# Spacing of the preparation-phase SBUF buffers against the attention buffers that reuse the same bytes

A Trainium2 kernel in raw Bass, reviewed for correctness before it was run.

## The reference

~~~python
import numpy as np
import jax
import jax.numpy as jnp
def _softmax(x, axis=-1):
    return jax.nn.softmax(x, axis=axis)
def _gelu(x):
    return jax.nn.gelu(x, approximate=True)
def _silu(x):
    return jax.nn.silu(x)
def _sigmoid(x):
    return jax.nn.sigmoid(x)
def _layernorm(x, axis=-1, eps=1e-05):
    m = jnp.mean(x, axis=axis, keepdims=True)
    v = jnp.var(x, axis=axis, keepdims=True)
    return (x - m) / jnp.sqrt(v + eps)
def _scatter_add(tgt, idx, src, axis=0):
    return tgt.at[idx].add(src)
def _segment_sum(src, seg, n):
    return jax.ops.segment_sum(src, seg, n)
kernel_name = 'mk_hybrid_d1_jaxref_r8_5dcdee'
def setup_inputs(seed: int=0):
    np.random.seed(seed)
    _w = jnp.asarray
    def _L0_attn_a_setup():
        import jax, jax.numpy as jnp
        import numpy as np
        DIM = 128
        H = 16
        HD = DIM // H // 2
        LAMBDA_INIT = 0.8 - 0.6 * float(np.exp(-0.3 * 0))
        EPS = 1e-05
        def _rms_norm(x, w, eps):
            return x * jax.lax.rsqrt(jnp.mean(jnp.square(x), axis=-1, keepdims=True) + eps) * w
        key = jax.random.key(seed)
        ks = jax.random.split(key, 9)
        B, N = (4, 512)
        return {'x': jax.random.normal(ks[0], (B, N, DIM), jnp.float32), 'w_qkv': jax.random.normal(ks[1], (3 * DIM, DIM), jnp.float32) * 0.02, 'w_proj': jax.random.normal(ks[2], (DIM, DIM), jnp.float32) * 0.02, 'b_proj': jnp.zeros((DIM,), jnp.float32), 'lambda_q1': jax.random.normal(ks[3], (HD,), jnp.float32) * 0.1, 'lambda_k1': jax.random.normal(ks[4], (HD,), jnp.float32) * 0.1, 'lambda_q2': jax.random.normal(ks[5], (HD,), jnp.float32) * 0.1, 'lambda_k2': jax.random.normal(ks[6], (HD,), jnp.float32) * 0.1, 'sub_norm_w': jnp.ones((2 * HD,), jnp.float32)}
    _L0_attn_a_in = _L0_attn_a_setup()
    def _L0_attn_b_setup():
        import jax, jax.numpy as jnp
        import numpy as np
        HID = 128
        HEADS = 16
        HEAD_DIM = HID // HEADS
        key = jax.random.key(seed)
        ks = jax.random.split(key, 6)
        N, S = (4, 512)
        scale = 1.0 / np.sqrt(HID)
        return {'x': jax.random.normal(ks[0], (N, S, HID), dtype=jnp.float32), 'Wq': jax.random.normal(ks[1], (HID, HID), dtype=jnp.float32) * scale, 'Wk': jax.random.normal(ks[2], (HID, HID), dtype=jnp.float32) * scale, 'Wv': jax.random.normal(ks[3], (HID, HID), dtype=jnp.float32) * scale, 'Wo': jax.random.normal(ks[4], (HID, HID), dtype=jnp.float32) * scale, 'bo': jnp.zeros((HID,), dtype=jnp.float32)}
    _L0_attn_b_in = _L0_attn_b_setup()
    def _L0_ffn_setup():
        import jax, jax.numpy as jnp
        import numpy as np
        TOP_K = 8
        key = jax.random.key(seed)
        ks = jax.random.split(key, 6)
        B, S, D, F, E = (2, 128, 128, 64, 64)
        x = jax.random.normal(ks[0], (B, S, D), dtype=jnp.float32)
        centroids = jax.random.normal(ks[1], (E, D), dtype=jnp.float32) * 0.05
        expert_biases = jnp.zeros((E,), dtype=jnp.float32)
        Ws_up = jax.random.normal(ks[2], (D, F), dtype=jnp.float32) / np.sqrt(D)
        Ws_down = jax.random.normal(ks[3], (F, D), dtype=jnp.float32) / np.sqrt(F)
        W_up = jax.random.normal(ks[4], (E, D, F), dtype=jnp.float32) / np.sqrt(D)
        W_down = jax.random.normal(ks[5], (E, F, D), dtype=jnp.float32) / np.sqrt(F)
        return {'x': x, 'centroids': centroids, 'expert_biases': expert_biases, 'Ws_up': Ws_up, 'Ws_down': Ws_down, 'W_up': W_up, 'W_down': W_down}
    _L0_ffn_in = _L0_ffn_setup()
    _d = {'L0_attn_a_x': _L0_attn_a_in['x'], 'L0_attn_a_w_qkv': _L0_attn_a_in['w_qkv'], 'L0_attn_a_w_proj': _L0_attn_a_in['w_proj'], 'L0_attn_a_b_proj': _L0_attn_a_in['b_proj'], 'L0_attn_a_lambda_q1': _L0_attn_a_in['lambda_q1'], 'L0_attn_a_lambda_k1': _L0_attn_a_in['lambda_k1'], 'L0_attn_a_lambda_q2': _L0_attn_a_in['lambda_q2'], 'L0_attn_a_lambda_k2': _L0_attn_a_in['lambda_k2'], 'L0_attn_a_sub_norm_w': _L0_attn_a_in['sub_norm_w'], 'L0_attn_b_Wq': _L0_attn_b_in['Wq'], 'L0_attn_b_Wk': _L0_attn_b_in['Wk'], 'L0_attn_b_Wv': _L0_attn_b_in['Wv'], 'L0_attn_b_Wo': _L0_attn_b_in['Wo'], 'L0_attn_b_bo': _L0_attn_b_in['bo'], 'L0_ffn_centroids': _L0_ffn_in['centroids'], 'L0_ffn_expert_biases': _L0_ffn_in['expert_biases'], 'L0_ffn_Ws_up': _L0_ffn_in['Ws_up'], 'L0_ffn_Ws_down': _L0_ffn_in['Ws_down'], 'L0_ffn_W_up': _L0_ffn_in['W_up'], 'L0_ffn_W_down': _L0_ffn_in['W_down']}
    _x0 = _d['L0_attn_a_x']
    _d['L0_attn_a_x'] = jax.random.normal(jax.random.fold_in(jax.random.key(seed), 1), (2, 1024, 128), dtype=_x0.dtype)
    del _x0
    return _d
def reference(L0_attn_a_x, L0_attn_a_w_qkv, L0_attn_a_w_proj, L0_attn_a_b_proj, L0_attn_a_lambda_q1, L0_attn_a_lambda_k1, L0_attn_a_lambda_q2, L0_attn_a_lambda_k2, L0_attn_a_sub_norm_w, L0_attn_b_Wq, L0_attn_b_Wk, L0_attn_b_Wv, L0_attn_b_Wo, L0_attn_b_bo, L0_ffn_centroids, L0_ffn_expert_biases, L0_ffn_Ws_up, L0_ffn_Ws_down, L0_ffn_W_up, L0_ffn_W_down):
    def _L0_attn_a_ref(x, w_qkv, w_proj, b_proj, lambda_q1, lambda_k1, lambda_q2, lambda_k2, sub_norm_w):
        import jax, jax.numpy as jnp
        import numpy as np
        DIM = 128
        H = 16
        HD = DIM // H // 2
        LAMBDA_INIT = 0.8 - 0.6 * float(np.exp(-0.3 * 0))
        EPS = 1e-05
        def _rms_norm(x, w, eps):
            return x * jax.lax.rsqrt(jnp.mean(jnp.square(x), axis=-1, keepdims=True) + eps) * w
        B, N, C = x.shape
        scale = HD ** (-0.5)
        qkv = x @ w_qkv.T
        q, k, v = jnp.split(qkv, 3, axis=-1)
        q = q.reshape(B, N, H, 2, HD)
        k = k.reshape(B, N, H, 2, HD)
        v = v.reshape(B, N, H, 2 * HD)
        lam = jnp.exp(jnp.sum(lambda_q1 * lambda_k1)) - jnp.exp(jnp.sum(lambda_q2 * lambda_k2)) + LAMBDA_INIT
        def sdpa(qi, ki):
            s = jnp.einsum('bnhd,bmhd->bhnm', qi, ki) * scale
            p = jax.nn.softmax(s, axis=-1)
            return jnp.einsum('bhnm,bmhe->bhne', p, v)
        a1 = sdpa(q[:, :, :, 0], k[:, :, :, 0])
        a2 = sdpa(q[:, :, :, 1], k[:, :, :, 1])
        o = a1 - lam * a2
        o = _rms_norm(o, sub_norm_w, EPS) * (1.0 - LAMBDA_INIT)
        o = o.transpose(0, 2, 1, 3).reshape(B, N, C)
        return o @ w_proj.T + b_proj
    def _L0_attn_b_ref(x, Wq, Wk, Wv, Wo, bo):
        import jax, jax.numpy as jnp
        import numpy as np
        HID = 128
        HEADS = 16
        HEAD_DIM = HID // HEADS
        N, S, _ = x.shape
        q = (x @ Wq).reshape(N, S, HEADS, HEAD_DIM)
        k = (x @ Wk).reshape(N, S, HEADS, HEAD_DIM)
        v = (x @ Wv).reshape(N, S, HEADS, HEAD_DIM)
        q = jnp.swapaxes(q, 1, 2)
        k = jnp.swapaxes(k, 1, 2)
        v = jnp.swapaxes(v, 1, 2)
        energy = jnp.einsum('nahd,nbhd->nab', q, k)
        attention = jax.nn.softmax(energy / np.sqrt(HEAD_DIM), axis=2)
        out = jnp.einsum('nab,nbsd->nasd', attention, v)
        out = out.reshape(N, S, HID)
        return out @ Wo + bo
    def _L0_ffn_ref(x, centroids, expert_biases, Ws_up, Ws_down, W_up, W_down):
        import jax, jax.numpy as jnp
        import numpy as np
        TOP_K = 8
        B, S, D = x.shape
        E = centroids.shape[0]
        T = B * S
        xf = x.reshape(T, D)
        shared = jax.nn.silu(xf @ Ws_up) @ Ws_down
        aff = xf @ centroids.T
        biased = aff + expert_biases
        _, idx = jax.lax.top_k(biased, TOP_K)
        sel = jnp.take_along_axis(aff, idx, axis=1)
        w = jax.nn.sigmoid(sel)
        w = w / (jnp.sum(w, axis=-1, keepdims=True) + 1e-08)
        cw = jnp.zeros((T, E), dtype=x.dtype).at[jnp.arange(T)[:, None], idx].add(w)
        h = jax.nn.silu(jnp.einsum('td,edf->etf', xf, W_up))
        y = jnp.einsum('etf,efd->etd', h, W_down)
        routed = jnp.einsum('etd,te->td', y, cw)
        return (shared + routed).reshape(B, S, D)
    x = L0_attn_a_x
    x = x + _L0_attn_a_ref(_layernorm(x, axis=-1), L0_attn_a_w_qkv, L0_attn_a_w_proj, L0_attn_a_b_proj, L0_attn_a_lambda_q1, L0_attn_a_lambda_k1, L0_attn_a_lambda_q2, L0_attn_a_lambda_k2, L0_attn_a_sub_norm_w)
    x = x + _L0_ffn_ref(_layernorm(x, axis=-1), L0_ffn_centroids, L0_ffn_expert_biases, L0_ffn_Ws_up, L0_ffn_Ws_down, L0_ffn_W_up, L0_ffn_W_down)
    x = x + _L0_attn_b_ref(_layernorm(x, axis=-1), L0_attn_b_Wq, L0_attn_b_Wk, L0_attn_b_Wv, L0_attn_b_Wo, L0_attn_b_bo)
    x = x + _L0_ffn_ref(_layernorm(x, axis=-1), L0_ffn_centroids, L0_ffn_expert_biases, L0_ffn_Ws_up, L0_ffn_Ws_down, L0_ffn_W_up, L0_ffn_W_down)
    return x
_drawn_inputs = setup_inputs
def setup_inputs(seed=0):
    import zlib
    import numpy as np
    out = dict(_drawn_inputs(seed))
    spreads = {'L0_attn_a_b_proj': (0.0, 0.1),
     'L0_attn_a_sub_norm_w': (1.0, 0.2),
     'L0_attn_b_bo': (0.0, 0.1),
     'L0_ffn_expert_biases': (0.0, 0.1)}
    factors = {'L0_attn_a_lambda_q1': 8.0,
     'L0_attn_a_lambda_k1': 8.0,
     'L0_attn_a_lambda_q2': 8.0,
     'L0_attn_a_lambda_k2': 8.0}
    for name, (base, spread) in spreads.items():
        noise = np.random.default_rng([zlib.crc32(name.encode()), seed]).standard_normal(out[name].shape)
        drawn = base * np.exp(spread * noise) if base else spread * noise
        out[name] = jnp.asarray(drawn.astype(out[name].dtype))
    for name, factor in factors.items():
        out[name] = (out[name] * factor).astype(out[name].dtype)
    return out
~~~

## The kernel before

This version failed with a data race:

~~~text
RaceCondition: Single-core race (core 0)
WRITE(KB) without proper synchronization with prior op READ(RAWSU) which is Activation instruction #50, but this WRITE is only synchronized with Activation instructions through #49.
Prior Instruction I-1244 : ACT Activation out=[dt.float32r@WSUH_set:[[128, 128], [1, 128]]] in=[dt.float32@RAWSU_set:[[128, 128], [1, 128]], 0, 1, 0] func=ActivationFunctionType.Copy  update:S[w_hi]++1
Current Instruction I-826 :  PL Memset wait:S[st_w1]>=224 out=[dt.float32@KB_set:[[4096, 128], [1, 4096]]] mode=Const constant=0  update:S[kb_zeroed]++1
~~~

Parts that the change does not touch are left out, as marked.

~~~python
from contextlib import ExitStack
import numpy as np
import concourse.bass as bass
from concourse import mybir
F32 = mybir.dt.float32
F32R = mybir.dt.float32r
BF16 = mybir.dt.bfloat16
ALU = mybir.AluOpType
ACT = mybir.ActivationFunctionType
AX_X = mybir.AxisListType.X
P = 128
BATCH, SEQ, DIM = 2, 1024, 128
NT = BATCH * SEQ // P
TB = SEQ // P
TOK = BATCH * SEQ
BANK = 512
NCH = TOK // BANK
LN_EPS = 1e-5
HEADS_A = 16
HD_A = DIM // HEADS_A // 2
SUBS = 2 * HEADS_A
R = 4
GPB = SUBS // R
NG = BATCH * GPB
VD = 2 * HD_A
SCALE_A = HD_A ** -0.5
LAMBDA_INIT = 0.8 - 0.6 * float(np.exp(-0.3 * 0))
EPS_A = 1e-5
Q_SLOTS = (0, 0, 0, 1, 2, 1)
K_SLOTS = (2, 1, 0, 0, 0, 1)
SHIFT_ROW = HD_A * len(Q_SLOTS)
STRIP = 32
STACK_WRITES = 16 * 2 * (len(Q_SLOTS) + 1)
QPG = 2 * TB
NQ = NG * QPG
LEAD = 20
BODY = 2 * QPG
HEAD_Q = 4
LOOPS = (NQ - BODY) // BODY
PRING = 4
HEADS_B = 16
HD_B = DIM // HEADS_B
SCALE_B = float(1.0 / np.sqrt(HD_B))
S0 = HEADS_B
S1 = SEQ // S0
E, F, TOPK = 64, 64, 8
PAIRS = E // 2
FULL = PAIRS // 2
WIDES = FULL + 1
LAG = 3
HPLACES = LAG + 1
ZSLOTS = 2
GSLOTS = 3
def max_pass_items():
    index = {}
    for g in range(-LEAD, NQ + 4):
        for key in quad_items(g):
            index[key] = len(index)
    return index
def quad_items(g):
    items = []
    if 0 <= g + LEAD < NQ:
        items.append(("max", g + LEAD, 0))
    if (g + 3) % QPG == 0 and 0 <= (g + 3) // QPG < NG:
        items.append(("shift", (g + 3) // QPG))
    if g >= 10 and (g - 10) % TB == 0 and (g - 10) // TB < 2 * NG:
        items.append(("out", (g - 10) // TB // 2, (g - 10) // TB % 2))
    if 0 <= g + LEAD < NQ:
        items.append(("max", g + LEAD, 1))
    return items
ITEM = max_pass_items()
ITEMS_PER_BODY = 2 * BODY + 2 + 4
def ring_order(names):
    return {n: i for i, n in enumerate(names)}
A_ITEM = ring_order(["wT"] + [("xT", c) for c in range(NCH)] + [("va", c) for c in range(NCH)] + ["centT"])
D_ITEM = ring_order([("qk", j, c) for c in range(NCH) for j in range(2)])
SIDE = {
    NQ - 28: [("rms_squares", 0), ("rms_sums", 0)], NQ - 26: [("rms_root", 0)], NQ - 25: [("rms_scale", 0)],
    NQ - 19: [("heads_T", 0)], NQ - 17: [("proj", 0), ("stats", ("f", 0))], NQ - 16: [("norm", ("f", 0))],
    NQ - 13: [("x_T", ("f", 0))], NQ - 10: [("affinity", 0)], NQ - 9: [("top", 0)], NQ - 8: [("sum", 0)], NQ - 4: [("gate_T", 0)],
    (0, 4): [("heads_T", 1)], (0, 6): [("proj", 1)], (0, 7): [("stats", ("f", 1))],
    (0, 9): [("norm", ("f", 1))], (0, 12): [("x_T", ("f", 1))], (0, 15): [("affinity", 1)], (0, 17): [("top", 1)],
    (0, 20): [("sum", 1)], (0, 24): [("rms_squares", 1)], (0, 25): [("rms_sums", 1), ("gate_T", 1)],
    (0, 27): [("rms_root", 1)], (0, 28): [("rms_scale", 1)],
}
for n in (1, 2, 4):
    SIDE.update({
        (n, 2): [("heads_T", n + 1)] if n < NCH else [],
        (n, 4): [("proj", n + 1)] if n < NCH else [],
        (n, 5): [("stats", ("f", n + 1))],
        (n, 7): [("norm", ("f", n + 1))],
        (n, 8): [("y_T", n - 1)],
        (n, 9): [("stats", ("b", n - 1))],
        (n, 11): [("x_T", ("f", n + 1)), ("norm", ("b", n - 1))],
        (n, 14): [("affinity", n + 1)], (n, 16): [("x_T", ("b", n - 1)), ("top", n + 1)],
        (n, 19): [("sum", n + 1)], (n, 24): [("gate_T", n + 1)],
    })
for n, b in ((2, 0), (4, 1)):
    SIDE.update({
        (n, 18): [("gram", b)], (n, 20): [("gram_k", b)], (n, 22): [("q_k", b)], (n, 25): [("energy", b)],
        (n, 26): [("soft_exp", b)], (n, 27): [("soft_mix", b)],
        (n, 30): [("mix_T", b)], (n + 1, 0): [("v_mix", b)],
        (n + 1, 2): [("v_all", 2 * b)], (n + 1, 3): [("v_all", 2 * b + 1)],
        (n + 1, 7): [("y_T", n)],
        (n + 1, 13): [("out_b", 2 * b)], (n + 1, 14): [("stats", ("f", 2 * b + NCH))],
        (n + 1, 15): [("out_b", 2 * b + 1)],
        (n + 1, 16): [("norm", ("f", 2 * b + NCH))],
        (n + 1, 18): [("x_T", ("f", 2 * b + NCH))] + ([("stats", ("b", 2))] if b == 0 else []),
        (n + 1, 20): [("norm", ("b", 2))] if b == 0 else [],
        (n + 1, 21): [("affinity", 2 * b + NCH)],
        (n + 1, 23): [("top", 2 * b + NCH)] + ([("x_T", ("b", 2))] if b == 0 else []),
        (n + 1, 25): [("sum", 2 * b + NCH)], (n + 1, 29): [("gate_T", 2 * b + NCH)],
    })
SIDE.update({
    (6, 1): [("stats", ("f", 7))], (6, 3): [("norm", ("f", 7))],
    (6, 6): [("x_T", ("f", 7))], (6, 8): [("y_T", 5)],
    (6, 10): [("affinity", 7)], (6, 12): [("top", 7)], (6, 15): [("sum", 7)], (6, 20): [("gate_T", 7)],
    (7, 8): [("y_T", 6)],
    (8, 0): [("y_T", 7)],
})
def full_before(g):
    n, w = divmod(g, WIDES)
    return n * FULL + min(w, FULL)
def is_full(g):
    return g % WIDES < FULL
SIDE_STEPS = sorted([k for k in SIDE if isinstance(k, int)]) + sorted([k for k in SIDE if not isinstance(k, int)])
SIDE_ITEM = ring_order([st for k in SIDE_STEPS for st in SIDE[k] if st[0] in (
    "heads_T", "proj", "x_T", "affinity", "gate_T", "y_T", "gram", "gram_k", "q_k", "energy", "mix_T", "v_mix",
    "v_all", "out_b")])
LN = ring_order([("a", c) for c in range(NCH)] + [st[1] for k in SIDE_STEPS for st in SIDE[k] if st[0] == "stats"])
def score_banks():
    first, wide = R * (NQ - BODY + HEAD_Q), R * (NQ - LEAD + 1)
    bank = {n: 4 + n % 3 for n in range(first - 3, wide)}
    for n in range(wide, R * NQ):
        bank[n] = 3 if n == wide else bank[n - 4]
    before = {n: max((m for m in bank if m < n and bank[m] == bank[n]), default=None) for n in bank}
    return bank, before
SCORE_BANK, TILE_BEFORE = score_banks()
TAIL_BANK, SIDE_BANK = 1, 7
DOWN_BANKS = (4, 5)
def chunk_of(key):
    return key[1] % NCH
def hybrid_layer(nc, x, w_qkv, w_proj, b_proj, lam_q1, lam_k1, lam_q2, lam_k2, sub_w,
                 w_q, w_k, w_v, w_o, b_o, cent, e_bias, ws_up, ws_down, w_up, w_down, out):
    ctx = ExitStack()
    with ctx:
        used = {}
        def sb(name, shape, dt=F32, where=ctx):
            used[where] = used.get(where, 0) + int(np.prod(shape[1:])) * (2 if dt == BF16 else 4)
            return where.enter_context(nc.sbuf_tensor(name, shape, dt))
        def sem(name):
            return ctx.enter_context(nc.semaphore(name))
        X = sb("X", [P, NT, DIM])
        XC = sb("XC", [P, NT, DIM])
        SQ = sb("SQ", [P, NT, DIM])
        XT = sb("XT", [P, TOK])
        WUH = sb("WUH", [P, E * F], F32R); WUL = sb("WUL", [P, E * F], F32R)
        WD = sb("WD", [P, PAIRS * DIM])
        WSUH = sb("WSUH", [P, P], F32R); WSUL = sb("WSUL", [P, P], F32R)
        WSD = sb("WSD", [P, DIM])
        ident = sb("ident", [P, P]); identb = sb("identb", [P, P], BF16)
        WQKV = sb("WQKV", [P, 3, DIM]); WPRJ = sb("WPRJ", [P, DIM]); CENT = sb("CENT", [E, DIM])
        WT = sb("WT", [P, 4, DIM])
        CT = sb("CT", [P, E]); WVT = sb("WVT", [P, DIM])
        T8 = sb("T8", [P, HD_B]); H16 = sb("H16", [P, HEADS_B])
        BLK = sb("BLK", [P, DIM])
        WB = sb("WB", [P, 4, DIM])
        BPROJ = sb("BPROJ", [P, DIM]); BO = sb("BO", [P, DIM]); EBIAS = sb("EBIAS", [P, E])
        SUBW = sb("SUBW", [P, 2, VD])
        LAM = sb("LAM", [P, 4, HD_A]); lam_p = sb("lam_p", [P, 2, HD_A]); lam_s = sb("lam_s", [P, 2])
        ln_st = sb("ln_st", [P, 2, 4, 6]); ln_mv = sb("ln_mv", [P, 2, 4, 2]); ln_ve = sb("ln_ve", [P, 2, 4])
        ln_inv = sb("ln_inv", [P, 2, 4]); ln_tmp = sb("ln_tmp", [P, 2, 4])
        rms_r = sb("rms_r", [P, TB * GPB * 2])
        POWER = sb("POWER", [P, 1])
        top8 = sb("top8", [P, 4, TOPK]); wsum = sb("wsum", [P, 4]); wrec = sb("wrec", [P, 4])
        lam_e = sb("lam_e", [P, 2]); neg_lam = sb("neg_lam", [P, 1])
        VALL = XC[:].rearrange("p t c -> p (t c)").rearrange("p (g t v) -> p g t v", g=NG, t=TB)
        O = XT[:].rearrange("p (g t v) -> p g t v", g=NG, t=TB)
        kept = used[ctx]
        prep = ExitStack()
        RAWU = sb("RAWU", [P, E * F], where=prep)
        PARTS = sb("PARTS", [P, 3, 2, TOK], BF16, where=prep)
        R1 = SQ[:, 0:2 * BANK // DIM, :].rearrange("p t c -> p (t c)").rearrange("p (j n) -> p j n", j=2)
        RAWSU = sb("RAWSU", [P, P], where=prep)
        ZEROS = sb("ZEROS", [P, SEQ], BF16, where=prep); ONES = sb("ONES", [P, SEQ], BF16, where=prep)
        prep.close()
        attn = ExitStack()
        PR = sb("PR", [P, PRING, R, BANK], where=attn)
        KB = sb("KB", [P, 2, R, SEQ], BF16, where=attn)
        QB = sb("QB", [P, 2, SEQ], BF16, where=attn)
        VG = sb("VG", [P, 2, TB, 2, STRIP], where=attn)
        OTS = sb("OTS", [P, 2, BANK], where=attn)
        SHP = sb("SHP", [P, 2, 3 * R * TB], BF16, where=attn)
        SHT = sb("SHT", [3 * R * TB, 2, P], BF16, where=attn)
        ZERO = sb("ZERO", [P, R * TB], where=attn)
        front = used[attn]
        QA = sb("QA", [P, 2, R, SEQ], BF16, where=attn)
        KA = sb("KA", [P, 2, SEQ], BF16, where=attn)
        NEGMAX = sb("NEGMAX", [P, 2, R * TB], where=attn); SHR = sb("SHR", [P, R * TB], where=attn)
        RD = sb("RD", [P, 4 * R], where=attn); TM = sb("TM", [P, 4 * R, VD], where=attn)
        attn.close()
        HF = sb("HF", [P, HPLACES, 2, BANK])
        YS = sb("YS", [P, BANK])
        GRAM = sb("GRAM", [P, BATCH, DIM]); GK = sb("GK", [P, BATCH, DIM])
        QK = sb("QK", [P, DIM]); QKR = sb("QKR", [P, HEADS_B])
        EN = sb("EN", [P, HEADS_B]); en_m = sb("en_m", [P, 1]); en_s = sb("en_s", [P, 1]); en_r = sb("en_r", [P, 1])
        MIXT = sb("MIXT", [P, DIM]); MIX = sb("MIX", [P, DIM]); VMIX = sb("VMIX", [P, BATCH, DIM])
        VP = sb("VP", [P, S0, S1]); RT = sb("RT", [P, SEQ])
        gap = (front - (used[ctx] - kept)) // 4
        if gap > 0:
            sb("gap", [P, gap])
        XH = sb("XH", [P, TOK], F32R); XL = sb("XL", [P, TOK], F32R)
        CWT = sb("CWT", [E, 2, BANK]); GATE = sb("GATE", [P, GSLOTS, 2, BANK])
        assert used[ctx] <= 207 * 1024, used[ctx]
        HSQ, CH = SQ[:, 0:TB, :], SQ[:, TB:TB + 4, 0:E]
        AFF, BI, EX, BR = (SQ[:, j:j + 2, :].rearrange("p t c -> p (t c)").rearrange("p (t e) -> p t e", e=E)
                           for j in (TB + 4, TB + 6, 0, 2))
        rms_s, rms_sd, rms_t = (SQ[:, TB + 4 + j, :] for j in range(3))
        PS = ctx.enter_context(nc.psum_tensor("PS", [P, 8, BANK], F32))
        q_stack = nc.dram_tensor("q_stack", (NG, R, STRIP, SEQ), BF16, kind="Internal").ap()
        k_stack = nc.dram_tensor("k_stack", (NG, R, STRIP, SEQ), BF16, kind="Internal").ap()
        gate_d = nc.dram_tensor("gate_d", (2 * NCH, E, BANK), F32, kind="Internal").ap()
        mixed_d = nc.dram_tensor("mixed_d", (BATCH, S0, HEADS_B, HD_B, S1), F32, kind="Internal").ap()
        shift_d = nc.dram_tensor("shift_d", (2, 3, R, SEQ), BF16, kind="Internal").ap()
        ld_x = [sem(f"ld_x{c}") for c in range(NCH)]
        ld_w, ld_mix, ld_exp, ld_b = (sem(n) for n in ("ld_w", "ld_mix", "ld_exp", "ld_b"))
        ld_up = sem("ld_up")
        ident_ok, identb_ok, const_ok = (sem(n) for n in ("ident_ok", "identb_ok", "const_ok"))
        a_full, a_free, d_full = sem("a_full"), sem("a_free"), sem("d_full")
        dve_step = sem("dve_step")
        pool_step = sem("pool_step")
        lam_in, lam_exp = sem("lam_in"), sem("lam_exp")
        qk_hi, qk_r1, qk_mid, qk_lo = (sem(n) for n in ("qk_hi", "qk_r1", "qk_mid", "qk_lo"))
        st_w = [sem(f"st_w{b}") for b in range(BATCH)]
        w_hi, w_lo = sem("w_hi"), sem("w_lo")
        xb_ok = sem("xb_ok")
        qa_ld = [sem(f"qa_ld{u}") for u in range(2)]
        kb_ld = [sem(f"kb_ld{u}") for u in range(2)]
        m_full, m_free, s_full, p_ready = (sem(n) for n in ("m_full", "m_free", "s_full", "p_ready"))
        av_done, o_evac, o_done, v_cp = (sem(n) for n in ("av_done", "o_evac", "o_done", "v_cp"))
        rd_ok, qa_zeroed, kb_zeroed = sem("rd_ok"), sem("qa_zeroed"), sem("kb_zeroed")
        sh_split, sh_w, sh_r = sem("sh_split"), sem("sh_w"), sem("sh_r")
        rms_sq, rms_var, rms_sd_ok, rms_r_ok, rms_step, heads_ok = (
            sem(n) for n in ("rms_sq", "rms_var", "rms_sd_ok", "rms_r_ok", "rms_step", "heads_ok"))
        side_full, side_free = sem("side_full"), sem("side_free")
        ln_var, ln_r_ok, ln_xn = sem("ln_var"), sem("ln_r_ok"), sem("ln_xn")
        bi_ok, top_ok, picked, wrec_ok = (sem(n) for n in ("bi_ok", "top_ok", "picked", "wrec_ok"))
        x_biased = sem("x_biased")
        xh_ok, xl_ok = sem("xh_ok"), sem("xl_ok")
        ex_ok, ch_ok = sem("ex_ok"), sem("ch_ok")
        z_full, silu_ok, hf_ok = (sem(n) for n in ("z_full", "silu_ok", "hf_ok"))
        gate_w = sem("gate_w")
        gate_ld = [sem(f"gate_ld{k}") for k in range(GSLOTS)]
        down_ok = sem("down_ok")
        y_evac = sem("y_evac")
        blk_ok, en_in, en_exp, mix_in = (sem(n) for n in ("blk_ok", "en_in", "en_exp", "mix_in"))
        mix_w = [sem(f"mix_w{b}") for b in range(BATCH)]
        mix_r = [sem(f"mix_r{b}") for b in range(BATCH)]
        stored = sem("stored")
        block = ctx.enter_context(nc.Block())
        @block.sync
        def _(sp):
            x_rows = x.rearrange("b (n p) c -> p (b n) c", p=P)
            for c in range(NCH):
                sp.dma_start(X[:, 4 * c:4 * c + 4, :], x_rows[:, 4 * c:4 * c + 4, :]).then_inc(ld_x[c], 16)
                if c == 0:
                    sp.dma_start(WQKV[:], w_qkv.rearrange("(j p) c -> p j c", p=P)).then_inc(ld_w, 16)
                    sp.dma_start(WPRJ[:], w_proj).then_inc(ld_w, 16)
            sp.wait_ge(const_ok, 2)
            def fill_shift_rows(b):
                for stack, fill in ((q_stack, ZEROS), (k_stack, ONES)):
                    rows = stack[b * GPB:(b + 1) * GPB, :, SHIFT_ROW:STRIP, :].rearrange("g r s n -> (g r) (s n)")
                    sp.dma_start(rows, fill[:].unsqueeze(1).to_broadcast([P, 2, SEQ])).then_inc(st_w[b], 16)
            def write_parts(b, part):
                for j, (stack, slots) in enumerate(((q_stack, Q_SLOTS), (k_stack, K_SLOTS))):
                    src = PARTS[:, part, j, b * SEQ:(b + 1) * SEQ]
                    places = [c for c, a in enumerate(slots) if a == part]
                    for c in places:
                        rows = stack[b * GPB:(b + 1) * GPB, :, HD_A * c:HD_A * (c + 1), :].rearrange("g r d n -> (g r) d n")
                        sp.dma_start(rows, src).then_inc(st_w[b], 16)
            def write_stacks(b):
                n = 2 * (NCH // BATCH) * (b + 1)
                for part, made in enumerate((qk_hi, qk_mid, qk_lo)):
                    sp.wait_ge(made, n)
                    write_parts(b, part)
            fill_shift_rows(0)
            write_stacks(0)
            def load(stack, tile, u, g, there):
                if tile is QB or tile is KA:
                    src = stack[bass.ds(g, 1), :, :, :].rearrange("o r s n -> (o r s) n")
                    sp.dma_start(tile[:, u, :], src).then_inc(there, 16)
                    return
                for r in range(R):
                    src = stack[bass.ds(g, 1), r, :, :].rearrange("o s n -> (o s) n")
                    sp.dma_start(tile[STRIP * r:STRIP * (r + 1), u, r, :], src).then_inc(there, 16)
            sp.wait_ge(st_w[0], STACK_WRITES)
            sp.wait_ge(qa_zeroed, 1)
            load(q_stack, QA, 0, 0, qa_ld[0])
            load(k_stack, KA, 0, 0, qa_ld[0])
            fill_shift_rows(1)
            write_stacks(1)
            load(q_stack, QA, 1, 1, qa_ld[1])
            load(k_stack, KA, 1, 1, qa_ld[1])
            sp.wait_ge(st_w[1], STACK_WRITES)
            load(q_stack, QB, 0, 0, sh_w)
            sp.wait_ge(kb_zeroed, 1)
            load(k_stack, KB, 0, 0, kb_ld[0])
            def shift_rows(i, s):
                u = s % 2
                sp.wait_ge(m_free, i * ITEMS_PER_BODY + (ITEM["shift", s] + 1))
                sp.dma_start(shift_d[u].rearrange("a r (t n) -> (a r t) n", n=P), SHT[:, u, :]).then_inc(sh_w, 16)
                sp.wait_ge(sh_w, i * 64 + 32 * (s + 1))
                for r in range(R):
                    lo = STRIP * r + SHIFT_ROW
                    sp.dma_start(QB[lo:lo + 3, u, :], shift_d[u, :, r, :]).then_inc(sh_r, 16)
            def group_loads(i, s, more=True):
                u = s % 2
                if s >= 2:
                    sp.wait_ge(s_full, i * (R * BODY) + R * QPG * (s - 1))
                if s:
                    load(q_stack, QB, u, i * 2 + s, sh_w)
                    load(k_stack, KB, u, i * 2 + s, kb_ld[u])
                shift_rows(i, s)
                if more:
                    sp.wait_ge(m_full, i * ITEMS_PER_BODY + (ITEM["max", QPG * s + QPG - 1, 1] + 1))
                    load(q_stack, QA, u, i * 2 + (s + 2), qa_ld[u])
                    load(k_stack, KA, u, i * 2 + (s + 2), qa_ld[u])
            group_loads(0, 0)
            group_loads(0, 1)
            with sp.Fori(0, NG // 2 - 2) as i:
                for s in (2, 3):
                    group_loads(i, s)
            for s in (NG - 2, NG - 1):
                group_loads(0, s, False)
            rows_out = out.rearrange("b (n p) c -> p (b n) c", p=P)
            def mix_out(b):
                sp.wait_ge(side_free, SIDE_ITEM["v_all", 2 * b + 1] + 1)
                sp.dma_start(mixed_d[b].rearrange("i a d j -> (a d) i j"), VP[:]).then_inc(mix_w[b], 16)
            def mix_back(b):
                sp.wait_ge(mix_w[b], 16)
                if b:
                    sp.wait_ge(side_free, SIDE_ITEM["out_b", 1] + 1)
                for i in range(S0):
                    sp.dma_start(RT[HD_B * i:HD_B * (i + 1), :].rearrange("d (a j) -> d a j", j=S1),
                                 mixed_d[b, i].rearrange("a d j -> d a j")).then_inc(mix_r[b], 16)
            def store(c):
                sp.wait_ge(side_free, SIDE_ITEM["y_T", NCH + c] + 1)
                sp.dma_start(rows_out[:, 4 * c:4 * c + 4, :], X[:, 4 * c:4 * c + 4, :]).then_inc(stored, 16)
            for n in range(2 * NCH):
                sp.wait_ge(side_free, SIDE_ITEM["gate_T", n] + 1)
                sp.dma_start(gate_d[n], CWT[:, n % 2, :]).then_inc(gate_w, 16)
                sp.wait_ge(gate_w, 16 * (n + 1))
                gates = gate_d[n].rearrange("(w u h) t -> w h u t", u=2, h=2)
                for w in range(FULL):
                    k = n * FULL + w
                    if k >= GSLOTS:
                        sp.wait_ge(hf_ok, k - GSLOTS + 1)
                    for h in range(2):
                        sp.dma_start(GATE[E * h:E * (h + 1), k % GSLOTS, :, :],
                                     gates[w, h].partition_broadcast(E)).then_inc(gate_ld[k % GSLOTS], 16)
                    if (n, w) in ((3, 5), (5, 5)):
                        mix_out((n - 3) // 2)
                    if (n, w) in ((3, 7), (5, 7)):
                        mix_back((n - 3) // 2)
                    if n > NCH and w == 8:
                        store(n - NCH - 1)
            store(NCH - 1)
            sp.wait_ge(stored, 16 * NCH)
        @block.gpsimd
        def _(pool):
            nsteps = [0]
            def link(ins):
                nsteps[0] += 1
                ins.then_inc(pool_step, 1)
                pool.wait_ge(pool_step, nsteps[0])
            link(nc.gpsimd.memset(ident[:], 0.0))
            nc.gpsimd.affine_select(out=ident[:], in_=ident[:], compare_op=ALU.not_equal, fill=1.0, base=0,
                                    pattern=[[-1, P]], channel_multiplier=1).then_inc(ident_ok, 1)
            pool.wait_ge(ident_ok, 1)
            nc.gpsimd.tensor_copy(identb[:], ident[:]).then_inc(identb_ok, 1)
            nc.gpsimd.memset(ZEROS[:], 0.0).then_inc(const_ok, 1)
            nc.gpsimd.memset(ONES[:], 1.0).then_inc(const_ok, 1)
# ... lines 383 to 1064 left out
_INS = ["L0_attn_a_x", "L0_attn_a_w_qkv", "L0_attn_a_w_proj", "L0_attn_a_b_proj", "L0_attn_a_lambda_q1",
# ... lines 1066 to 1068 left out
_OUTS = [((BATCH, SEQ, DIM), "float32")]
def kernel(**inputs):
# ... lines 1071 to 1076 left out
    for name in _INS:
        a = _np.ascontiguousarray(inputs[name])
        arrays[f"in_{name}_dram"] = a
        args.append(nc.dram_tensor(f"in_{name}_dram", a.shape, _mybir.dt.from_np(a.dtype), kind="ExternalInput").ap())
    for i, (shape, dtype) in enumerate(_OUTS):
        dt = _mybir.dt.from_np(_np.dtype(dtype))
        args.append(nc.dram_tensor(f"out_{i}_dram", shape, dt, kind="ExternalOutput").ap())
# ... lines 1084 to 1087 left out
~~~

## The change

The preparation buffers and the attention buffers share one SBUF region, because `prep` is closed before `attn` is opened. A 16 KiB spacer after `RAWU` moves `PARTS`, `RAWSU`, `ZEROS` and `ONES` up. The zeroing of `KB` then falls only on staging bytes whose readers are covered by the `st_w` waits, and the raw shared-expert weights no longer lie under `KB`. No instruction, semaphore or data path changes.

~~~diff
--- before.py
+++ after.py
@@ -178,8 +178,9 @@
         O = XT[:].rearrange("p (g t v) -> p g t v", g=NG, t=TB)
         kept = used[ctx]
         prep = ExitStack()
         RAWU = sb("RAWU", [P, E * F], where=prep)
+        sb("apart", [P, PAIRS * DIM], where=prep)
         PARTS = sb("PARTS", [P, 3, 2, TOK], BF16, where=prep)
         R1 = SQ[:, 0:2 * BANK // DIM, :].rearrange("p t c -> p (t c)").rearrange("p (j n) -> p j n", j=2)
         RAWSU = sb("RAWSU", [P, P], where=prep)
         ZEROS = sb("ZEROS", [P, SEQ], BF16, where=prep); ONES = sb("ONES", [P, SEQ], BF16, where=prep)
~~~

## The check

The check is the build for the chip, then a run in the instruction-level simulator with its race detector on. The run must end, and the outputs must be finite and agree with the reference within bounds. The ways it can end:

A. it passes
B. a data race: two accesses to the same memory (SBUF, PSUM or DRAM) that nothing orders, a PSUM bank conflict among them
C. a semaphore race: a wait that different increments can meet, or an increment or clear that is not ordered with a wait and can change what the wait sees
D. deadlock or hang: instructions wait on each other for ever, whether the build finds the cycle, the simulator stops, or the run times out
E. NaN or inf turns up in an output or on the way
F. wrong values: finite, but they differ from the reference by more than the check allows
G. a read of memory that was never written or still holds another tile's data, or an access out of bounds
H. the build refuses the kernel: no space, an operand or instruction that the hardware rules do not allow, or a check of the builder such as low-precision accumulation
I. the chip stops the program with an error

## The review, before the run

The edit changes addresses only, so the question is which buffers now share bytes and what orders them. Offsets are bytes per partition from the end of `kept`.

**Old prep layout**
- `RAWU` 0–16384, `PARTS` 16384–40960, `RAWSU` 40960–41472.
- `ZEROS` 41472–43520, `ONES` 43520–45568.

**New prep layout**
- `RAWU` 0–16384, `apart` 16384–32768, `PARTS` 32768–57344.
- `RAWSU` 57344–57856, `ZEROS` 57856–59904, `ONES` 59904–61952.

**Attention layout, unchanged**
- `PR` 0–32768, `KB` 32768–49152, `QB` 49152–53248, `VG` 53248–57344.
- `OTS` 57344–61440, `SHP` 61440–61824, `SHT` 61824–62336, `ZERO` 62336–62464.
- `QA` starts at 62464.

**The reported race.** `KB` used to cover `RAWSU`. It now covers exactly parts 0 and 1 of `PARTS` (8192 bytes each), so the reported pair no longer overlaps.

**KB memset against PARTS.** The Pool memset waits for `st_w1 >= 224`. `STACK_WRITES` is 16·2·7 = 224: two fills plus twelve part writes per batch, 14·16. Batch 0 is covered transitively. SP runs `sp.wait_ge(st_w[0], STACK_WRITES)` before it issues any batch 1 write. Engine reads of the hi and mid parts should precede `qk_lo`, for which SP waits before the last part write. The producers of those parts are not shown.

**QB against PARTS part 2.** `QB` lies on its first half (j = 0). `sp.wait_ge(st_w[1], STACK_WRITES)` stands directly before `load(q_stack, QB, 0, 0, sh_w)`. Group 0 data needs only batch 0, so this wait looks written for just this overlap.

**VG against PARTS part 2, j = 1.** This overlap is new relative to the failing version. `VG` must not be cleared or filled before the lo part has been written out. Its writer is not shown. It is safe if the writer follows the `st_w1` wait, for instance on Pool after the `KB` memset.

**OTS against RAWSU, ZEROS and part of ONES.** `OTS` is written after the first attention-times-V product. That product needs scores from `QB` and `KB`, hence `st_w[1]`, and exponentials that should follow Activation #50 in program order. The remaining reader of `RAWSU` is presumably the WSUL residual. It must be ordered through `w_lo`, and that code is not shown.

**SHP and the first 128 bytes of SHT against ONES.** This is the place that deserves the least trust. `fill_shift_rows(1)` reads `ONES` and is issued after the first `QA` load. The split for group 0 can follow maxima that depend only on `qa_ld`. Those loads do not prove that the fill has finished. If Pool does the split after its `KB` memset, program order supplies `st_w1`. If VectorE does it with no such wait, the detector would report it.

**PR.** It now meets only `RAWU` and the unused spacer; before, it also met parts 0 and 1. This is strictly less overlap.

**QA, KA, NEGMAX, ZERO.** Prep ends at 61952, below `ZERO` at 62336 and `QA` at 62464. An early clear of `QA` for `qa_zeroed` stays safe. `XH` starts no lower than `front`, so it is clear of prep too.

**Capacity.** Prep grows to 61952 bytes, still below the attention total of 83904. The largest extent does not change. `apart` is never read or written, like the existing `gap`.

**Counts and numerics.** No semaphore, shape or dtype is touched. Code beyond the old race point did not complete in the failing run, so some unrelated risk remains.

The spacer has the size of `WD`. With the spacer, the `KB` and `QB` guards fit the overlaps exactly, and prep ends just short of `QA`. This looks like the layout for which the waits were designed, which supports `VG`, `SHP` and `OTS` being ordered as well.

Chances: A 0.68, B 0.19, C 0.01, D 0.03, E 0.01, F 0.04, G 0.02, H 0.01, I 0.01.

Forecast: A.

## The result

The version failed with a data race.

~~~text
RaceCondition: Single-core race (core 0)
WRITE(GATE) without proper synchronization with prior op READ(RD) which is DVE instruction #759, but this WRITE is only synchronized with DVE instructions through #756. The current op is SDMA packets on HWDGE queue of SP (qSPDynamicHW) engines 0,1,2,3,4,5,6,7,8,9,10,11,12,13,14,15 (#275 on engine 0).
Prior Instruction I-3408 : DVE TensorTensor wait:S[rd_ok]>=62 out=[dt.float32@TM_set:[[128, 128], [1, 128]]] in=[dt.float32@PS_set:[[4096, 128], [32, 16], [1, 8]], dt.float32@RD_set:[[16, 128], [1, 16], [0, 8]]] op=AluOpType.mult  update:S[m_free]++1
Current Instruction I-313 :  SP DMACopy wait:S[gate_w]>=16 out=[dt.float32@GATE_set:[[3072, 64], [512, 2], [1, 512]]] in=[dt.float32@gate_d_set:[[0, 64], [1024, 2], [1, 512]]] queue=qSPDynamicHW mode=Copy oob_is_err=True cce_op=AluOpType.bypass single_packet=False ant_dge_precooked=False  update:S[gate_ld0]+=16
~~~

## The repair

A later version passed the same check. Against the failing version:

~~~diff
--- before.py
+++ after.py
@@ -201,19 +201,19 @@
         RD = sb("RD", [P, 4 * R], where=attn); TM = sb("TM", [P, 4 * R, VD], where=attn)
         attn.close()
         HF = sb("HF", [P, HPLACES, 2, BANK])
         YS = sb("YS", [P, BANK])
         GRAM = sb("GRAM", [P, BATCH, DIM]); GK = sb("GK", [P, BATCH, DIM])
         QK = sb("QK", [P, DIM]); QKR = sb("QKR", [P, HEADS_B])
         EN = sb("EN", [P, HEADS_B]); en_m = sb("en_m", [P, 1]); en_s = sb("en_s", [P, 1]); en_r = sb("en_r", [P, 1])
         MIXT = sb("MIXT", [P, DIM]); MIX = sb("MIX", [P, DIM]); VMIX = sb("VMIX", [P, BATCH, DIM])
         VP = sb("VP", [P, S0, S1]); RT = sb("RT", [P, SEQ])
-        gap = (front - (used[ctx] - kept)) // 4
+        gap = (used[attn] - (used[ctx] - kept)) // 4
         if gap > 0:
             sb("gap", [P, gap])
         XH = sb("XH", [P, TOK], F32R); XL = sb("XL", [P, TOK], F32R)
         CWT = sb("CWT", [E, 2, BANK]); GATE = sb("GATE", [P, GSLOTS, 2, BANK])
         assert used[ctx] <= 207 * 1024, used[ctx]
         HSQ, CH = SQ[:, 0:TB, :], SQ[:, TB:TB + 4, 0:E]
         AFF, BI, EX, BR = (SQ[:, j:j + 2, :].rearrange("p t c -> p (t c)").rearrange("p (t e) -> p t e", e=E)
                            for j in (TB + 4, TB + 6, 0, 2))
         rms_s, rms_sd, rms_t = (SQ[:, TB + 4 + j, :] for j in range(3))
~~~

## Why

The fault lies between the attention buffers and the expert buffers that reuse their bytes. The changed lines do not create it. The spacer moves only `prep` buffers; `attn` and the later buffers keep their addresses.

**The addresses**, in bytes per partition from the end of `kept`, as the code's own `used` counts them:
- `front = used[attn]` is taken after `ZERO`, at 62464.
- Behind it come `QA` 62464–78848, `KA` to 82944, `NEGMAX` to 83200, `SHR` to 83328, `RD` 83328–83392 and `TM` to 83904.
- `gap = (front - (used[ctx] - kept)) // 4` pads the expert side only up to 62464.
- From there `XH` and `XL` take 62464–78848, `CWT` 78848–82944 and `GATE` 82944–95232.

So `XH` and `XL` lie over `QA`, and `CWT` over `KA`. The start of `GATE` slot 0 lies over `NEGMAX`, `SHR`, `RD` and `TM`. By the `used` count, `RD` falls on columns 96–111 of slot 0, u = 0.

**The lifetimes.** NQ is 256 and LEAD is 20. By `quad_items`, the last `max` item is at step 235 and the last `shift` at 237, so `QA` and `KA` finish early. The `out` items stand at 10 + 8k for k up to 31, so the last three are at 242, 250 and 258. The prior instruction multiplies `PS` by `RD` and increments `m_free`, so it belongs to an `out` item. `RD` and `TM` are therefore used to the end of attention, but stand behind `front` among buffers that die early.

**The writer.** `("gate_T", 0)` is scheduled at `NQ - 4`, step 252. SP waits for its `side_free`, stores `CWT`, waits `gate_w` and issues the `GATE` load. The message's `gate_w>=16` and `gate_ld0` identify n = 0, w = 0, and the wait sits on the first DMA, h = 0. The guard `if k >= GSLOTS:` with `hf_ok` does not apply at k = 0. SP's last `m_free` wait covers only `ITEM["shift", s]` for the last group, at step 237. The detector finds the write ordered after DVE #756, while #759 still reads `RD`.

**The repair.** `gap = (used[attn] - (used[ctx] - kept)) // 4` pads to 83904. By the `used` count, `XH` then starts at the end of `attn` and `GATE` at 104384, so none of `XH`, `XL`, `CWT` and `GATE` shares a byte with attention. This is a cure for the reported overlap: the bytes that these four shared with attention are gone, at a cost of 21440 more bytes per partition. `HF` to `RT` still lie over `PR`, as before. The repair is this one line, and it leaves the spacer in place. The passing run therefore also shows that the new `prep` layout is ordered against `attn`.

A smaller move, not run, would allocate `RD` and `TM` before `front` is taken. `front` would become 63040 and `GATE` would start at 83520, still over `NEGMAX` and `SHR`. Their last uses would then have to be checked.

**Not settled.** The Vector code is left out, so which `out` item #759 belongs to is open. If each `out` raised `rd_ok` twice, 62 would fall in the 31st, at step 250. What ties `gate_T` 0 to #756 is also not shown. The version before the change has the same `RD` and `GATE` addresses. By the code it held the same fault, but its run stopped at the earlier race.

## On a chip

It could do harm on a chip: a gate DMA that lands before the multiply replaces the factors in `RD` on partitions 0–63, and the attention output scaled by them is then wrong; the detector found no wait that stops it. The Trainium skill's page "Trainium Architecture — The Big Picture" says that engines synchronise only through semaphores and that unsynchronised access to the same memory is a real hazard. Whether the timing on silicon would hit the window is not run.

## The review in hindsight

The step that went wrong is the framing: "The edit changes addresses only, so the question is which buffers now share bytes and what orders them." The review then compared `prep` with `attn`, and `XH` only with `prep` ("`XH` starts no lower than `front`, so it is clear of prep too"). It never compared `attn` with the buffers placed after `gap`. That those overlaps were ordered was taken for granted, although the earlier run had stopped before showing it.

The review had both numbers it needed: `front` at 62464 and the attention total of 83904. Adding `XH`, `XL` and `CWT`, 20480 bytes, puts `GATE` at 82944, over `RD` and `TM`. `quad_items` puts the last `out` at step 258, while `SIDE` has `("gate_T", 0)` at `NQ - 4`, which is 252. Both were visible before any run, though the code that uses `RD` is left out and its use in the `out` items had to be inferred.

"Code beyond the old race point did not complete in the failing run, so some unrelated risk remains" named the right danger but was not worked out. The prep layout arithmetic was right, and the passing run, which keeps that layout, bears out its judgement that those overlaps are ordered.

## What to carry to other kernels

When a run stopped at a race, treat every later phase as unchecked: a change that removes the first race can expose the next one. Where phases share memory, lay out all of them and check each overlapping pair, including pairs the change does not move. When a cut such as `front` marks what may be reused early, check which wait orders the last use of every buffer behind it before the first write of whatever lands there; one small long-lived buffer among short-lived ones is enough to race.
